# A change to a kernel

A Trainium2 kernel in raw Bass. Each change is traced through the code before it is run; then its result is given, and at the end why.

## The inputs

From the reference program:

~~~python
kernel_name = 'mk_flamingo_gated_d2_seqx_r8_30edf2'
~~~

The reference program's inputs, by name, type and shape:

~~~text
x: float32 [8, 256, 256]
ctx_1024: float32 [8, 64, 128]
g_xattn: float32 [2]
g_ffn: float32 [2]
L0_xattn_Wq: float32 [256, 2048]
L0_xattn_Wk: float32 [128, 2048]
L0_xattn_Wv: float32 [128, 2048]
L0_xattn_Wo: float32 [2048, 256]
L0_xattn_gq: float32 [128]
L0_xattn_gk: float32 [128]
L0_ffn_router_weight: float32 [64, 256]
L0_ffn_e_bias: float32 [64]
L0_ffn_w_gate: float32 [64, 256, 88]
L0_ffn_w_up: float32 [64, 256, 88]
L0_ffn_w_down: float32 [64, 88, 256]
L0_ffn_sh_gate: float32 [256, 88]
L0_ffn_sh_up: float32 [256, 88]
L0_ffn_sh_down: float32 [88, 256]
L1_xattn_Wq: float32 [256, 256]
L1_xattn_bq: float32 [256]
L1_xattn_Wk: float32 [128, 256]
L1_xattn_bk: float32 [256]
L1_xattn_Wv: float32 [128, 256]
L1_xattn_bv: float32 [256]
L1_xattn_Wkv_dca: float32 [128, 512]
L1_xattn_bkv_dca: float32 [512]
L1_xattn_qn_w: float32 [16]
L1_xattn_qn_b: float32 [16]
L1_xattn_kn_w: float32 [16]
L1_xattn_kn_b: float32 [16]
L1_xattn_kn_dca_w: float32 [16]
L1_xattn_kn_dca_b: float32 [16]
L1_xattn_Wo: float32 [256, 256]
L1_xattn_bo: float32 [256]
L1_ffn_gate_weight: float32 [8, 256]
L1_ffn_gate_up_weights: float32 [8, 352, 256]
L1_ffn_down_weights: float32 [8, 256, 176]
L1_ffn_shared_gate_up: float32 [704, 256]
L1_ffn_shared_down: float32 [256, 352]
~~~

## The kernel

This version passes the check below. Parts that the changes do not touch are left out, as marked.

~~~python
from contextlib import ExitStack
import concourse.bass as bass
from concourse import mybir
F32 = mybir.dt.float32
I32 = mybir.dt.int32
ACT = mybir.ActivationFunctionType
ALU = mybir.AluOpType
AX = mybir.AxisListType
P = 128
B, SQ, DIM = 8, 256, 256
SKV, CDIM = 64, 128
T = B * SQ
NT = T // P
G = 4
NG = NT // G
C = DIM // P
H0, D0 = 16, 128
E0, I0, K0 = 64, 88, 8
# ... lines 19 to 24 stand in the diff
FAR = 1e30
EPS0 = 1e-5
EPS1 = 1e-6
class Ring:
    def __init__(self, banks, full, free):
        self.banks, self.full, self.free = banks, full, free
    def end(self):
        return RingEnd(self)
class RingEnd:
    def __init__(self, ring):
        self.ring, self.base, self.even, self.k = ring, 0, 0, 0
    def at(self, before, each=0, i=0):
        assert each % 2 == 0
        self.base, self.even, self.k = before + each * i, before % 2, 0
# ... lines 39 to 42 left out
    def fill(self, pe):
        pos, bank = self._take()
        if not (isinstance(pos, int) and pos < len(self.ring.banks)):
            pe.wait_ge(self.ring.free, pos - len(self.ring.banks) + 1)
        return bank
    def read(self, eng):
        pos, bank = self._take()
        eng.wait_ge(self.ring.full, pos + 1)
        return bank
    def evacuated(self, eng, back=1):
        eng.wait_ge(self.ring.free, self.base + self.k - back + 1)
# ... lines 54 to 57 left out
        self.eng, self.sem, self.base, self.k = eng, sem, 0, 0
    def at(self, base):
        self.base, self.k = base, 0
    def add(self, ins):
        ins.then_inc(self.sem, 1)
        self.k += 1
        return self.k
    def wait(self, k=None):
        self.eng.wait_ge(self.sem, self.base + (self.k if k is None else k))
def flamingo(nc, a, out, stages=4):
    with ExitStack() as ctx:
        def sb(name, shape, dt=F32, scope=ctx):
            return scope.enter_context(nc.sbuf_tensor(name, shape, dt))
        def sem(name):
            return ctx.enter_context(nc.semaphore(name))
        bank = [ctx.enter_context(nc.psum_tensor(f"bank{n}", [P, 512], F32)) for n in range(8)]
        q_ring = Ring([bank[0], bank[1]], sem("q_full"), sem("q_free"))
        s_ring = Ring([bank[2], bank[3]], sem("s_full"), sem("s_free"))
        t_ring = Ring([bank[4], bank[5]], sem("t_full"), sem("t_free"))
        o_banks = [bank[6], bank[7]]
        n_bank = bank[7]
        x = sb("x", [P, NT, DIM])
# ... lines 80 to 85 stand in the diff
        stats = sb("stats", [P, G, 6])
        mv = sb("mv", [P, G, 2])
        var = sb("var", [P, G])
        rstd = sb("rstd", [P, G])
        soft = sb("soft", [P, G, 1024])
        attnT = sb("attnT", [P, 2, 8, P])
        small = sb("small", [P, G, 2, 32])
# ... lines 93 to 97 left out
        before = sb("before", [P, 8, 8])
# ... lines 99 to 103 left out
        spare = sb("spare", [P, E0])
# ... lines 105 to 107 left out
        ctx_rows = sb("ctx_rows", [P, CDIM])
        ctxT = sb("ctxT", [P, 3 * SKV])
# ... lines 110 to 127 left out
        y2_rows = sb("y2_rows", [P, 2, K0 * DIM])
        y2_sum = sb("y2_sum", [P, 2, DIM])
# ... lines 130 to 146 left out
        combine_w = sb("combine_w", [P, G, E1 + 2])
        act_v = soft[:].rearrange("p j n -> p (j n)")[:, 0:2 * FC * P].rearrange("p (b n) -> p b n", b=2)
# ... lines 149 to 176 stand in the diff
        y2 = nc.dram_tensor("y2", (K0 * T + E0 * CAP, DIM), F32, kind="Internal").ap()
        const_ready = sem("const_ready")
# ... lines 179 to 186 left out
        ctx_loaded = sem("ctx_loaded")
        dve_chain = sem("dve_chain")
        wait_done, pe_wait_done, pool_wait_done = sem("wait_done"), sem("pe_wait_done"), sem("pool_wait_done")
        ln_var = sem("ln_var")
        ln_rstd = sem("ln_rstd")
        xn_ready = sem("xn_ready")
# ... lines 193 to 199 left out
        shifted = sem("shifted")
        exp_done = sem("exp_done")
        attn_ready = sem("attn_ready")
        o_full = sem("o_full")
# ... lines 204 to 214 left out
        slot_chain = sem("slot_chain")
# ... lines 216 to 223 left out
        y2_loaded = [sem(f"y2_loaded{q}") for q in range(2)]
        y2_used = sem("y2_used")
# ... lines 226 to 239 stand in the diff
        gate_shifted = sem("gate_shifted")
        gate_exp = sem("gate_exp")
# ... lines 242 to 244 left out
        ctx_d = a["ctx_1024"].rearrange("b s c -> (b s) c")
# ... lines 246 to 248 left out
        Q2, S2, T2 = Q_PREP + Q_STEP * NG - 8, S_PREP + S_STEP * NG - 8, T_PREP + T_STEP * NG - 6
        QR, SR, TR = 2, 2, 4
# ... lines 251 to 257 stand in the diff
        @block.sync
        def _(sp):
            sp.dma_start(x[:, 0:G, :], x_d[:, 0:G, :]).then_inc(x_loaded, 16)
            sp.dma_start(ctx_rows[:], ctx_d[0:P, :]).then_inc(ctx_loaded, 16)
            sp.dma_start(wk[:], a["L0_xattn_Wk"]).then_inc(w1_loaded, 16)
# ... lines 263 to 283 left out
            for e in done1.values():
                sp.wait_ge(e, 1)
            for q in range(4):
# ... lines 287 to 303 stand in the diff
                    sp.dma_start(kn[b0 + MAIN:b0 + SKV, n, :], a["L1_xattn_kn_dca_" + name].partition_broadcast(
                        SKV - MAIN)).then_inc(w3_loaded, 16)
            sp.dma_start(ctx_rows[:], ctx_d[0:P, :]).then_inc(ctx_loaded, 16)
# ... lines 307 to 310 left out
            for q in range(4):
                sp.wait_ge(y_stored[q], 32 * NQ)
            y2_d = y2[0:K0 * T, :].rearrange("(n p k) d -> n p (k d)", p=P, k=K0)
            def load_y2(n, q):
                sp.dma_start(y2_rows[:, q], y2_d[bass.ds(n, 1)].rearrange("n p k -> p (n k)")).then_inc(
# ... lines 316 to 335 stand in the diff
            sp.wait_ge(stored, 16)
        @block.gpsimd
        def _(pool):
            pool.memset(ident[:], 0.0).then_inc(ident_zero, 1)
# ... lines 340 to 348 left out
            pool.affine_select(out=before[:], in_=before[:], compare_op=ALU.is_gt, fill=0.0,
                               base=0, pattern=[[1, 8], [-1, 8]], channel_multiplier=0).then_inc(r_const, 1)
            pool.affine_select(out=ident[:], in_=ident[:], compare_op=ALU.not_equal, fill=1.0,
                               base=0, pattern=[[-1, P]], channel_multiplier=1).then_inc(const_ready, 1)
            def inverse_root(dst, src, n, wanted, done, value):
                pool.wait_ge(wanted, value)
                pool.tensor_tensor(dst, src, neghalf[:, 0:n], ALU.pow).then_inc(done, 1)
# ... lines 356 to 390 left out
                    scatter(i, q)
# ... lines 392 to 402 stand in the diff
                            k_blocks[:, b, c], k1T[:, c, b * SKV:(b + 1) * SKV].unsqueeze(1).to_broadcast([P, 8, SKV]),
                            head_mask[:].unsqueeze(2).to_broadcast([P, 8, SKV]), ALU.mult).then_inc(k_blocks_ready, 1)
            for q in range(4):
                pool.wait_ge(y_stored[q], 32 * NQ)
            pool.memset(head_mask[:], 1.0).then_inc(mask_step, 1)
            pool.wait_ge(mask_step, 1)
            pool.affine_select(out=head_mask[:], in_=head_mask[:], compare_op=ALU.is_ge, fill=0.0, base=0,
                               pattern=[[-D1, 8]], channel_multiplier=1).then_inc(mask_step, 1)
            pool.wait_ge(mask_step, 2)
# ... lines 412 to 419 stand in the diff
        def _(dve):
            qr = q_ring.end()
            ch = Chain(dve, dve_chain)
            dve.memset(ones[:], 1.0).then_inc(const_ready, 1)
            dve.sem_inc(o_read, 2)
# ... lines 425 to 427 left out
            def layer_norm(m, eps, i=None, dst=xn):
                i = m if i is None else i
                dve.sem_inc(wait_done, 1)
                for j in range(G):
                    ch.add(dve.bn_stats(stats[:, j, :], x[:, G * i + j, :]))
                ch.wait()
                dve.sem_inc(wait_done, 1)
                for j in range(G):
                    ch.add(dve.bn_aggr(mv[:, j, :], stats[:, j, :]))
                ch.wait()
                dve.tensor_scalar(var[:], mv[:, :, 1], eps, None, ALU.add).then_inc(ln_var, 1)
                dve.wait_ge(ln_rstd, m + 1)
                for j in range(G):
                    dve.tensor_scalar(dst[:, j, 0:DIM], x[:, G * i + j, :], mv[:, j, 0:1], rstd[:, j:j + 1],
                                      ALU.subtract, ALU.mult).then_inc(xn_ready, 1)
# ... lines 443 to 487 left out
            LN_CHAIN, K_CHAIN, SOFT_CHAIN = 2 * G, 2, 4 * G
            PREP_CHAIN = LN_CHAIN + K_CHAIN
            STEP_CHAIN = LN_CHAIN + K_CHAIN + SOFT_CHAIN
# ... lines 491 to 661 left out
            def experts(i, last):
                qr.at(Q3, 4, i)
                for q in range(4):
# ... lines 665 to 674 left out
                    for e in range(2):
                        dve.tensor_scalar(y[:, q, e, :], o_banks[q % 2][:, e * DIM:(e + 1) * DIM],
                                          xg[:, q, e, bass.ds(DIM + 8 * i + 2 * q + e, 1)], None,
                                          ALU.mult).then_inc(y_ready if e else idx_ready, 1)
            first_step = 0
            experts(0, False)
# ... lines 681 to 755 stand in the diff
                    ch.add(dve.tensor_reduce(small[:, j, 1, at], v, AX.X, ALU.add))
                ch.wait()
# ... lines 758 to 825 stand in the diff
                def wide_(v):
                    return v.unsqueeze(2).to_broadcast([P, G, E1])
# ... lines 828 to 841 left out
            def products(i, j):
                for p in range(5):
                    dve.wait_ge(s_ring.free, S5 + SM * i + 5 * j + p + 1)
                    b = qr.read(dve)
                    for e in range(2):
                        at = (2 * p + e) * F1
                        ins = dve.scalar_tensor_tensor(
# ... lines 849 to 852 left out
            def mixture(i, last):
# ... lines 854 to 857 left out
                products(i, 1)
                for j in range(G):
                    if j == 2 and not last:
                        dve.wait_ge(t_ring.full, T5 + TM * i + 2)
                        layer_norm(3 * NG + i + 1, EPS0, i + 1)
                    residual(3 * NG + i, j, i, 3)
                    if j + 2 < G:
                        products(i, j + 2)
                assert last or ch.k == MIX_CHAIN, ch.k
            MIX_BASE = ATT_BASE + ATT_CHAIN * NG + LN_CHAIN + 1
            MIX_CHAIN = 5 + 6 + LN_CHAIN
            ch.at(MIX_BASE - LN_CHAIN - 1)
            ch.add(dve.memset(combine_w[:, :, E1:E1 + 2], 1.0))
            ch.wait()
            dve.wait_ge(o_read, 2 + 3 * NT)
            layer_norm(3 * NG, EPS0, 0)
            with dve.Fori(0, NG - 1) as i:
                mixture(i, False)
            mixture(NG - 1, True)
            dve.drain().then_inc(x_done, 1)
        @block.scalar
        def _(act):
            sr, tr, qr = s_ring.end(), t_ring.end(), q_ring.end()
            act.dma_start(gates[:, 0:2], a["g_xattn"].partition_broadcast(P)).then_inc(gates_loaded, 16)
# ... lines 882 to 891 left out
            def kv_evacuate(m):
                act.activation(ctxT[:, 0:P], tr.read(act)[:, 0:P], ACT.Copy).then_inc(t_ring.free, 1)
                act.activation(ctxT[:, P:P + SKV], tr.read(act)[:, 0:SKV], ACT.Copy).then_inc(t_ring.free, 1)
                for p in range(8):
                    b = sr.read(act)
                    w = vw[:, m % 2]
                    lo = w[0:SKV, :, p, :]
# ... lines 899 to 963 left out
            def experts(i, last):
                tr.at(T3 + 1, 4, i)
                sr.at(S3, 4, i)
                for q in range(4):
                    act.activation(act_g[:, q % 2, :], sr.read(act)[0:I0, 0:2 * P],
                                   ACT.Silu).then_inc(s_ring.free, 1)
# ... lines 970 to 972 left out
            transposed(0)
# ... lines 974 to 994 stand in the diff
                def attn_out(j):
                    for g in range(2):
                        act.activation(attnT[:, j % 2, 4 * g:4 * g + 4, :], tr.read(act)[:].rearrange(
                            "p (h t) -> p h t", h=4), ACT.Copy).then_inc(t_ring.free, 1)
                def context_out(j):
                    act.activation(c1T[:, j % 2], tr.read(act)[:, 0:DIM].rearrange("p (c t) -> p c t", c=C),
                                   ACT.Copy).then_inc(t_ring.free, 1)
                exponential(0)
                exponential(1)
# ... lines 1004 to 1018 stand in the diff
                for c in range(C):
                    act.activation(xnT[:, c, :], tr.read(act)[:], ACT.Copy).then_inc(t_ring.free, 1)
                for half in range(2):
# ... lines 1022 to 1045 left out
        def _(pe):
# ... lines 1047 to 1123 left out
                def transpose_attn(j):
                    pe.wait_ge(attn_ready, G * i + j + 1)
                    for g in range(2):
                        b = tr.fill(pe)
                        for k in range(4):
                            at = (4 * g + k) * P
                            mm = pe.transpose(b[:, k * P:(k + 1) * P], soft[:, j, at:at + P], ident[:])
                        mm.then_inc(t_ring.full, 1)
# ... lines 1132 to 1220 left out
            transpose_rows(0, 0)
            experts(0, False)
# ... lines 1223 to 1240 stand in the diff
                    for k in range(2):
                        j = 2 * half + k
                        for c in range(C):
# ... lines 1244 to 1260 stand in the diff
                for j in range(G):
                    for c in range(C):
# ... lines 1263 to 1268 stand in the diff
                    for g in range(2):
                        b = tr.fill(pe)
                        for k in range(4):
                            at = (4 * g + k) * P
                            mm = pe.transpose(b[:, k * P:(k + 1) * P], soft[:, j, at:at + P], ident[:])
                        mm.then_inc(t_ring.full, 1)
# ... lines 1275 to 1286 stand in the diff
                    b = tr.fill(pe)
                    for c in range(C):
                        mm = pe.transpose(b[:, c * P:(c + 1) * P], c1[:, j % 2, c * P:(c + 1) * P], ident[:])
                    mm.then_inc(t_ring.full, 1)
# ... lines 1291 to 1319 stand in the diff
                tr.at(T5, TM, i)
                transpose_xn(3 * NG + i)
                for half in range(2):
# ... lines 1323 to 1362 left out
            with pe.Fori(0, NG) as i:
# ... lines 1364 to 1370 stand in the diff
    import numpy as np
# ... lines 1372 to 1375 left out
    laid_out = {name: inputs[name] for name in _INS}
# ... lines 1377 to 1379 left out
    gu = np.asarray(inputs["L1_ffn_gate_up_weights"]).reshape(E1, 2, F1, DIM)
    shared = np.asarray(inputs["L1_ffn_shared_gate_up"]).reshape(2, 2, F1, DIM).transpose(1, 0, 2, 3)
    gu = np.concatenate([gu, shared], axis=0).reshape(5, 2, 2, F1, DIM)
# ... lines 1383 to 1388 stand in the diff
        arrays[f"in_{name}"] = v
        args[name] = nc.dram_tensor(f"in_{name}", v.shape, mybir.dt.from_np(v.dtype), kind="ExternalInput").ap()
# ... lines 1391 to 1394 left out
~~~

## The check

Each version is built for the chip and then run in the instruction-level simulator with its race detector on. The run must end, and the outputs must be finite and agree with the reference within bounds. A version can fail by a data race, a semaphore race, a deadlock, NaN or inf, wrong values, a read of memory that it has not written, or a refusal by the build. The simulator fills memory that was never written with NaN and refuses most reads of bytes that still belong to an earlier tile.

## Change 1, to the kernel above

~~~diff
--- before.py
+++ after.py
@@ -19,6 +19,7 @@
 CAP = 128
 ROW = DIM + E0
 H1, D1, MAIN = 16, 16, 48
+QK = G * H1 + H1
 E1, F1 = 8, 176
 W1 = (E1 + 2) * F1
 FC = -(-W1 // P)
@@ -80,6 +81,7 @@
         ident = sb("ident", [P, P])
         ones = sb("ones", [P, P])
         neghalf = sb("neghalf", [P, 64])
+        newton = sb("newton", [P, 80])
         gates = sb("gates", [P, 4])
         xn = sb("xn", [P, G, DIM])
         xnT = sb("xnT", [P, C, G * P])
@@ -149,28 +151,23 @@
         logits = sb("logits", [P, G * E1])
         rank_t = sb("rank_t", [P, 2, G * E1 * E1])
         gate_s = sb("gate_s", [P, 3, G * E1])
-        is_main = sb("is_main", [P, 2])
         head_mask = sb("head_mask", [P, 8])
-        kv_raw = sb("kv_raw", [P, 2, 2 * DIM])
-        k1 = sb("k1", [P, 3, H1, D1])
-        v1 = sb("v1", [P, 2, H1, D1])
-        k1_stat = sb("k1_stat", [P, 2, H1])
+        qk1 = sb("qk1", [P, QK, D1])
+        qk1_sq = sb("qk1_sq", [P, QK, D1])
+        qk1_stat = sb("qk1_stat", [P, 2, QK])
         k1T = sb("k1T", [P, C, P])
         k_blocks = sb("k_blocks", [P, 2, C, 8, SKV])
-        v_blocks = sb("v_blocks", [P, 2, 8, 2, D1])
-        q1 = sb("q1", [P, G * H1, D1])
-        q1_sq = sb("q1_sq", [P, G * H1, D1])
-        q1_stat = sb("q1_stat", [P, 2, G * H1])
+        v_blocks = sb("v_blocks", [P, 2, 2, 8, 2, D1])
         q1T = sb("q1T", [P, C, G * P])
         c1 = sb("c1", [P, 2, DIM])
         c1T = sb("c1T", [P, 2, C, P])
-        o1 = sb("o1", [P, 2, DIM])
+        ctx1T = sb("ctx1T", [P, 2, 3 * SKV])
         wq1 = sb("wq1", [P, C, DIM])
         wkv1 = sb("wkv1", [P, 2, 2 * DIM])
         wo1 = sb("wo1", [P, C, DIM])
         bq1 = sb("bq1", [P, DIM])
-        bkv1 = sb("bkv1", [P, 2, 2 * DIM])
-        bo1 = sb("bo1", [P, DIM])
+        bkv1 = sb("bkv1", [P, 2 * DIM])
+        bo1 = sb("bo1", [1, DIM])
         qn = sb("qn", [P, 2, D1])
         kn = sb("kn", [P, 2, D1])
         table = nc.dram_tensor("table", (T + 1, ROW), F32, kind="Internal").ap()
@@ -226,14 +223,13 @@
         w3_loaded = sem("w3_loaded")
         w4_loaded = sem("w4_loaded")
         mask_step = sem("mask_step")
-        masks_ready = sem("masks_ready")
-        k1_var = sem("k1_var")
-        k1_rstd = sem("k1_rstd")
+        combined = sem("combined")
+        combine_step = sem("combine_step")
         k1_ready = sem("k1_ready")
         v1_ready = sem("v1_ready")
         k_blocks_ready = sem("k_blocks_ready")
-        q1_var = sem("q1_var")
-        q1_rstd = sem("q1_rstd")
+        q1_centred = sem("q1_centred")
+        q1_squared = sem("q1_squared")
         q1_ready = sem("q1_ready")
         c1_full = sem("c1_full")
         c1_ready = sem("c1_ready")
@@ -251,7 +247,9 @@
         Q3, S3, T3 = Q2 + QR * NG, S2 + SR * NG, T2 + TR * NG + 1
         NQ = E0 // 8
         Q4, S4, T4 = Q3 + 4 * NQ, S3 + 4 * NQ, T3 + 4 * NQ
-        QA, SA, TA = 6, 8, 20
+        QA, SA, TA = 4, 8, 18
+        W3 = 8 + 2 * 6
+        TF = 6
         Q5, S5, T5 = Q4 + QA * NG, S4 + SA * NG, T4 + TA * NG
         QM, SM, TM = 20, 20, 20
         block = ctx.enter_context(nc.Block())
@@ -287,17 +285,16 @@
                 load_experts(0, q)
             for dst, src in ((wq1[:], a["L1_xattn_Wq"].rearrange("(c p) n -> p c n", p=P)),
                              (wo1[:], a["L1_xattn_Wo"].rearrange("(c p) n -> p c n", p=P)),
-                             (wkv1[:, 0, 0:DIM], a["L1_xattn_Wk"]), (wkv1[:, 0, DIM:2 * DIM], a["L1_xattn_Wv"]),
-                             (wkv1[:, 1, :], a["L1_xattn_Wkv_dca"]),
+                             (wkv1[:, 0, :], a["L1_kv_main"]), (wkv1[:, 1, :], a["L1_xattn_Wkv_dca"]),
                              (bq1[:], a["L1_xattn_bq"].partition_broadcast(P)),
-                             (bo1[:], a["L1_xattn_bo"].partition_broadcast(P)),
-                             (bkv1[:, 0, 0:DIM], a["L1_xattn_bk"].partition_broadcast(P)),
-                             (bkv1[:, 0, DIM:2 * DIM], a["L1_xattn_bv"].partition_broadcast(P)),
-                             (bkv1[:, 1, :], a["L1_xattn_bkv_dca"].partition_broadcast(P)),
+                             (bo1[:], a["L1_xattn_bo"].unsqueeze(0)),
                              (qn[:, 0, :], a["L1_xattn_qn_w"].partition_broadcast(P)),
                              (qn[:, 1, :], a["L1_xattn_qn_b"].partition_broadcast(P))):
                 sp.dma_start(dst, src).then_inc(w3_loaded, 16)
             for b0 in (0, SKV):
+                sp.dma_start(bkv1[b0:b0 + MAIN, :], a["L1_bkv_main"].partition_broadcast(MAIN)).then_inc(w3_loaded, 16)
+                sp.dma_start(bkv1[b0 + MAIN:b0 + SKV, :], a["L1_xattn_bkv_dca"].partition_broadcast(
+                    SKV - MAIN)).then_inc(w3_loaded, 16)
                 for n, name in enumerate(("w", "b")):
                     sp.dma_start(kn[b0:b0 + MAIN, n, :], a["L1_xattn_kn_" + name].partition_broadcast(MAIN)).then_inc(
                         w3_loaded, 16)
@@ -316,20 +313,26 @@
                     y2_loaded[q], 16)
             load_y2(0, 0)
             load_y2(1, 1)
+            def more_y2(i, tiles):
+                for k in range(tiles):
+                    sp.wait_ge(y2_used, G * i + k + 1)
+                    load_y2(G * i + k + 2, k % 2)
+            def next_context(i):
+                sp.wait_ge(t_ring.full, T4 + 1 if i is first_group else T4 + TF + TA * (i - 1) + 1)
+                sp.dma_start(ctx_rows[:], ctx_d[(i + 1) * P:(i + 2) * P, :] if i is first_group else
+                             ctx_d[bass.ds((i + 1) * P, P), :]).then_inc(ctx_loaded, 16)
+            first_group = 0
+            more_y2(0, G)
+            next_context(0)
             sp.dma_start(gu1[:], a["L1_gu"].rearrange("(c p) e g n -> p c e g n", p=P)).then_inc(w4_loaded, 16)
             full = (FC - 1) * P
             sp.dma_start(dn1[:, 0:FC - 1, :], a["L1_down"][0:full, :].rearrange("(f p) n -> p f n", p=P)).then_inc(
                 w4_loaded, 16)
             sp.dma_start(dn1[0:W1 - full, FC - 1, :], a["L1_down"][full:W1, :]).then_inc(w4_loaded, 16)
             sp.dma_start(gate1[:], a["L1_gateT"].rearrange("(c p) e -> p c e", p=P)).then_inc(w4_loaded, 16)
-            def more_y2(i, tiles):
-                for k in range(tiles):
-                    sp.wait_ge(y2_used, G * i + k + 1)
-                    load_y2(G * i + k + 2, k % 2)
-            with sp.Fori(0, NG - 1) as i:
+            with sp.Fori(1, NG - 1) as i:
                 more_y2(i, G)
-                sp.wait_ge(t_ring.full, T4 + TA * i + 2)
-                sp.dma_start(ctx_rows[:], ctx_d[bass.ds((i + 1) * P, P), :]).then_inc(ctx_loaded, 16)
+                next_context(i)
             more_y2(NG - 1, G - 2)
             sp.wait_ge(x_done, 1)
             sp.dma_start(out_d, x[:]).then_inc(stored, 16)
@@ -392,11 +395,21 @@
             with pool.Fori(0, NQ - 1) as i:
                 experts(i, False)
             experts(NQ - 1, True)
-            def attention(i):
-                inverse_root(rstd[:], var[:], G, ln_var, ln_rstd, 2 * NG + i + 1)
-                inverse_root(k1_stat[:, 1, :], k1_stat[:, 0, :], H1, k1_var, k1_rstd, i + 1)
-                inverse_root(q1_stat[:, 1, :], q1_stat[:, 0, :], G * H1, q1_var, q1_rstd, i + 1)
-                pool.wait_ge(t_ring.free, T4 + TA * i + 6)
+            def combine(i):
+                for j in range(G):
+                    r, base = y2_rows[:, j % 2], 4 * (G * i + j)
+                    pool.wait_ge(y2_loaded[j % 2], 16 * (2 * i + j // 2 + 1))
+                    for n, half in enumerate((4 * DIM, 2 * DIM, DIM)):
+                        pool.tensor_tensor(r[:, 0:half], r[:, 0:half], r[:, half:2 * half],
+                                           ALU.add).then_inc(combine_step, 1)
+                        pool.wait_ge(combine_step, base + n + 1)
+                    pool.sem_inc(pool_wait_done, 1)
+                    pool.tensor_scalar(r[:, 0:DIM], r[:, 0:DIM], gates[:, 2:3], None, ALU.mult).then_inc(combine_step, 1)
+                    pool.wait_ge(combine_step, base + 4)
+                    xj = x[:, G * i + j, :]
+                    pool.tensor_tensor(xj, xj, r[:, 0:DIM], ALU.add).then_inc(y2_used, 1)
+            def key_blocks(i):
+                pool.wait_ge(t_ring.free, T4 + TF - 2 + TA * i)
                 for b in range(2):
                     for c in range(C):
                         pool.tensor_tensor(
@@ -412,8 +425,12 @@
             pool.affine_select(out=head_mask[:], in_=head_mask[:], compare_op=ALU.is_ge, fill=0.0, base=D1 - 1,
                                pattern=[[D1, 8]], channel_multiplier=-1).then_inc(mask_step, 1)
             pool.wait_ge(mask_step, 3)
-            with pool.Fori(0, NG) as i:
-                attention(i)
+            pool.memset(ctx1T[:], 0.0).then_inc(mask_step, 1)
+            combine(0)
+            with pool.Fori(0, NG - 1) as i:
+                combine(i + 1)
+                key_blocks(i)
+            key_blocks(NG - 1)
             with pool.Fori(0, NG) as i:
                 inverse_root(rstd[:], var[:], G, ln_var, ln_rstd, 3 * NG + i + 1)
         @block.vector
@@ -681,75 +698,92 @@
             with dve.Fori(1, NQ - 1) as i:
                 experts(i, False)
             experts(NQ - 1, True)
-            def combine(i):
-                for j in range(G):
-                    dve.wait_ge(y2_loaded[j % 2], 16 * (2 * i + j // 2 + 1))
-                    s_ = y2_sum[:, j % 2, :]
-                    ch.add(dve.tensor_reduce(s_, y2_rows[:, j % 2].rearrange("p (k d) -> p d k", k=K0), AX.X,
-                                             ALU.add))
+            def inverse_root(y_, v, n):
+                t = newton[:, 0:n]
+                ch.add(dve.tensor_scalar(y_.bitcast(I32), v.bitcast(I32), 1, None, ALU.logical_shift_right))
+                ch.wait()
+                ch.add(dve.tensor_scalar(y_.bitcast(I32), y_.bitcast(I32), -1.0, float(0x5F3759DF), ALU.mult,
+                                         ALU.add))
+                ch.wait()
+                for _ in range(3):
+                    ch.add(dve.tensor_tensor(t, y_, y_, ALU.mult))
                     ch.wait()
-                    xj = x[:, G * i + j, :]
-                    dve.scalar_tensor_tensor(out=xj, in0=s_, scalar=gates[:, 2:3], in1=xj, op0=ALU.mult,
-                                             op1=ALU.add).then_inc(y2_used, 1)
-                dve.wait_ge(y2_used, G * (i + 1))
-            def norm_of(v, sq, stat, wanted):
-                n = v.shape[1]
-                wide_stat = stat[:, 0, :].unsqueeze(2).to_broadcast([P, n, D1])
-                ch.add(dve.tensor_reduce(stat[:, 0, :], v, AX.X, ALU.add))
-                ch.wait()
-                ch.add(dve.scalar_tensor_tensor(out=v, in0=wide_stat, scalar=-1.0 / D1, in1=v, op0=ALU.mult,
-                                                op1=ALU.add))
-                ch.wait()
-                ch.add(dve.tensor_tensor(sq, v, v, ALU.mult))
-                ch.wait()
-                ch.add(dve.tensor_reduce(stat[:, 0, :], sq, AX.X, ALU.add))
-                ch.wait()
-                dve.tensor_scalar(stat[:, 0, :], stat[:, 0, :], 1.0 / D1, EPS1, ALU.mult,
-                                  ALU.add).then_inc(wanted, 1)
-            def affine_of(v, stat, weights, ready):
-                n = v.shape[1]
-                ch.add(dve.tensor_tensor(v, v, stat[:, 1, :].unsqueeze(2).to_broadcast([P, n, D1]), ALU.mult))
-                ch.wait()
-                ch.add(dve.tensor_tensor(v, v, weights[:, 0, :].unsqueeze(1).to_broadcast([P, n, D1]), ALU.mult))
-                ch.wait()
-                dve.tensor_tensor(v, v, weights[:, 1, :].unsqueeze(1).to_broadcast([P, n, D1]),
-                                  ALU.add).then_inc(ready, 1)
+                    ch.add(dve.scalar_tensor_tensor(out=t, in0=t, scalar=-0.5, in1=v, op0=ALU.mult, op1=ALU.mult))
+                    ch.wait()
+                    ch.add(dve.scalar_tensor_tensor(out=y_, in0=t, scalar=1.5, in1=y_, op0=ALU.add, op1=ALU.mult))
+                    ch.wait()
+            ROOT_CHAIN = 11
+            def over_head(v, n=D1):
+                return v.unsqueeze(2).to_broadcast([P, v.shape[1], n])
+            def normed(i, eps):
+                dve.sem_inc(wait_done, 1)
+                for j in range(G):
+                    ch.add(dve.bn_stats(stats[:, j, :], x[:, G * i + j, :]))
+                ch.wait()
+                dve.sem_inc(wait_done, 1)
+                for j in range(G):
+                    ch.add(dve.bn_aggr(mv[:, j, :], stats[:, j, :]))
+                ch.wait()
+                ch.add(dve.tensor_scalar(var[:], mv[:, :, 1], eps, None, ALU.add))
+                ch.wait()
+                inverse_root(rstd[:], var[:], G)
+                for j in range(G):
+                    dve.tensor_scalar(xn[:, j, :], x[:, G * i + j, :], mv[:, j, 0:1], rstd[:, j:j + 1],
+                                      ALU.subtract, ALU.mult).then_inc(xn_ready, 1)
+            NORMED_CHAIN = 2 * G + 1 + ROOT_CHAIN
+            def project(i, par):
+                b = qr.read(dve)[:].rearrange("p (s h d) -> p s h d", s=2, h=H1)
+                bias = bkv1[:].rearrange("p (s h d) -> p s h d", s=2, h=H1)
+                def values(o, bt, v_):
+                    rows = slice(o * SKV, (o + 1) * SKV)
+                    return dve.tensor_tensor(
+                        v_blocks[rows, par, bt, :, o, :], v_[rows].rearrange("p (q o) d -> p q o d", o=2)[:, :, o, :],
+                        bias[rows, 1].rearrange("p (q o) d -> p q o d", o=2)[:, :, o, :], ALU.add)
+                for o in range(2):
+                    values(o, o, b[:, 1])
+                dve.tensor_tensor(qk1[:, G * H1:QK, :], b[:, 0], bias[:, 0], ALU.add).then_inc(q_ring.free, 1)
+                b = qr.read(dve)[:, 0:DIM].rearrange("p (h d) -> p h d", h=H1)
+                values(0, 1, b)
+                values(1, 0, b).then_inc(q_ring.free, 1)
+                for half in range(2):
+                    dve.tensor_tensor(
+                        qk1[:, 2 * half * H1:2 * (half + 1) * H1, :].rearrange("p (j h) d -> p j (h d)", j=2),
+                        qr.read(dve)[:].rearrange("p (j n) -> p j n", j=2),
+                        bq1[:].unsqueeze(1).to_broadcast([P, 2, DIM]), ALU.add).then_inc(q_ring.free, 1)
+            def centre(i):
+                qr.evacuated(dve)
+                ch.add(dve.tensor_reduce(qk1_stat[:, 0, :], qk1[:], AX.X, ALU.add))
+                ch.wait()
+                dve.scalar_tensor_tensor(out=qk1[:], in0=over_head(qk1_stat[:, 0, :]), scalar=-1.0 / D1, in1=qk1[:],
+                                         op0=ALU.mult, op1=ALU.add).then_inc(q1_centred, 1)
+            def scale(i):
+                dve.wait_ge(q1_squared, i + 1)
+                ch.add(dve.tensor_reduce(qk1_stat[:, 0, :], qk1_sq[:], AX.X, ALU.add))
+                ch.wait()
+                ch.add(dve.tensor_scalar(qk1_stat[:, 0, :], qk1_stat[:, 0, :], 1.0 / D1, EPS1, ALU.mult, ALU.add))
+                ch.wait()
+                inverse_root(qk1_stat[:, 1, :], qk1_stat[:, 0, :], QK)
+                k_, q_ = qk1[:, G * H1:QK, :], qk1[:, 0:G * H1, :]
+                for v, w, lo, ready in ((k_, kn, G * H1, k1_ready), (q_, qn, 0, q1_ready)):
+                    n = v.shape[1]
+                    ch.add(dve.tensor_tensor(v, v, over_head(qk1_stat[:, 1, lo:lo + n]), ALU.mult))
+                    ch.wait()
+                    ch.add(dve.tensor_tensor(v, v, w[:, 0, :].unsqueeze(1).to_broadcast([P, n, D1]), ALU.mult))
+                    ch.wait()
+                    dve.tensor_tensor(v, v, w[:, 1, :].unsqueeze(1).to_broadcast([P, n, D1]),
+                                      ALU.add).then_inc(ready, 1)
+            FRONT_CHAIN = NORMED_CHAIN + 1 + 2 + ROOT_CHAIN + 4
             SPANS = ((0, MAIN), (MAIN, SKV))
-            def kv_attention(i):
-                for swapped in range(2):
-                    for n in range(2):
-                        dve.tensor_tensor(kv_raw[:, n, :], qr.read(dve)[:], bkv1[:, n, :],
-                                          ALU.add).then_inc(q_ring.free, 1)
-                    qr.evacuated(dve)
-                    main = kv_raw[:, 0, :].rearrange("p (h s d) -> p h s d", h=H1, s=2)
-                    last = kv_raw[:, 1, :].rearrange("p (s h d) -> p h s d", h=H1, s=2)
-                    parts = ((v1[:, swapped], 1),) if swapped else ((k1[:, 0], 0), (v1[:, 0], 1))
-                    for dst, s_ in parts:
-                        ch.add(dve.tensor_scalar(k1[:, 1 + s_], main[:, :, s_, :], is_main[:, 0:1], None, ALU.mult))
-                    ch.wait()
-                    for dst, s_ in parts:
-                        ch.add(dve.scalar_tensor_tensor(out=dst, in0=last[:, :, s_, :], scalar=is_main[:, 1:2],
-                                                        in1=k1[:, 1 + s_], op0=ALU.mult, op1=ALU.add))
-                    ch.wait()
-                    if not swapped:
-                        norm_of(k1[:, 0], k1[:, 1], k1_stat, k1_var)
-                for b in range(2):
-                    for o in range(2):
-                        rows = slice(o * SKV, (o + 1) * SKV)
-                        v_ = v1[rows, b ^ o].rearrange("p (q o) d -> p q o d", o=2)[:, :, o, :]
-                        dve.tensor_copy(v_blocks[rows, b, :, o, :], v_).then_inc(v1_ready, 1)
-                dve.wait_ge(k1_rstd, i + 1)
-                affine_of(k1[:, 0], k1_stat, kn, k1_ready)
             def soft_spans(j):
                 s_ = soft[:, j, :].rearrange("p (h k) -> p h k", h=H1)
                 return [(s_[:, :, lo:hi], hi - lo, slice(n * H1, (n + 1) * H1)) for n, (lo, hi) in enumerate(SPANS)]
             def soft2_front(i, j):
+                dve.wait_ge(s_ring.free, S4 + SA * i + 2 * j + 2)
                 for v, n, at in soft_spans(j):
                     ch.add(dve.tensor_reduce(small[:, j, 0, at], v, AX.X, ALU.max))
                 ch.wait()
                 for v, n, at in soft_spans(j):
-                    mx = small[:, j, 0, at].unsqueeze(2).to_broadcast([P, H1, n])
-                    dve.tensor_tensor(v, v, mx, ALU.subtract).then_inc(shifted, 1)
+                    dve.tensor_tensor(v, v, over_head(small[:, j, 0, at], n), ALU.subtract).then_inc(shifted, 1)
             def soft2_back(i, j):
                 dve.wait_ge(exp_done, NT + G * i + j + 1)
                 for v, n, at in soft_spans(j):
@@ -758,68 +792,62 @@
                 ch.add(dve.reciprocal(small[:, j, 1, :], small[:, j, 1, :]))
                 ch.wait()
                 for v, n, at in soft_spans(j):
-                    sm = small[:, j, 1, at].unsqueeze(2).to_broadcast([P, H1, n])
-                    dve.tensor_tensor(v, v, sm, ALU.mult).then_inc(attn_ready, 1)
+                    dve.tensor_tensor(v, v, over_head(small[:, j, 1, at], n), ALU.mult).then_inc(attn_ready, 1)
             def context_out(i, j):
                 dve.wait_ge(c1_full, G * i + j + 1)
                 dve.tensor_copy(c1[:, j % 2, :], o_banks[j % 2][:, 0:DIM]).then_inc(c1_ready, 1)
             def attention_out(i, j):
                 dve.wait_ge(o_full, G * (2 * NG + i) + j + 1)
-                ch.add(dve.tensor_tensor(o1[:, j % 2, :], o_banks[j % 2][:, DIM:2 * DIM], bo1[:], ALU.add))
-                ch.wait()
                 xj = x[:, G * i + j, :]
-                dve.scalar_tensor_tensor(out=xj, in0=o1[:, j % 2, :], scalar=gates[:, 1:2], in1=xj,
+                dve.scalar_tensor_tensor(out=xj, in0=o_banks[j % 2][:, DIM:2 * DIM], scalar=gates[:, 1:2], in1=xj,
                                          op0=ALU.mult, op1=ALU.add).then_inc(o_read, 1)
-            def attention(i):
-                ch.at(ATT_BASE + ATT_CHAIN * i)
-                qr.at(Q4, QA, i)
-                combine(i)
-                layer_norm(2 * NG + i, EPS0, i)
-                kv_attention(i)
-                for half in range(2):
-                    dve.tensor_tensor(
-                        q1[:, 2 * half * H1:2 * (half + 1) * H1, :].rearrange("p (j h) d -> p j (h d)", j=2),
-                        qr.read(dve)[:].rearrange("p (j n) -> p j n", j=2),
-                        bq1[:].unsqueeze(1).to_broadcast([P, 2, DIM]), ALU.add).then_inc(q_ring.free, 1)
-                qr.evacuated(dve)
-                norm_of(q1[:], q1_sq[:], q1_stat, q1_var)
-                dve.wait_ge(q1_rstd, i + 1)
-                affine_of(q1[:], q1_stat, qn, q1_ready)
-                for j in range(G):
-                    dve.wait_ge(s_ring.free, S4 + SA * i + 2 * j + 2)
-                    soft2_front(i, j)
-                    if j:
-                        soft2_back(i, j - 1)
-                    if j == 2:
-                        context_out(i, 0)
-                    if j == 3:
-                        context_out(i, 1)
-                soft2_back(i, G - 1)
+            def attention(i, last):
+                ch.at(ATT_BASE + FRONT_CHAIN + ATT_CHAIN * i)
+                qr.at(Q4 + QA, QA, i)
+                if not last:
+                    dve.wait_ge(y2_used, G * (i + 2))
+                    normed(i + 1, EPS0)
+                soft2_front(i, 0)
+                soft2_front(i, 1)
+                soft2_back(i, 0)
+                if not last:
+                    project(i + 1, (i + 1) % 2)
+                soft2_front(i, 2)
+                soft2_back(i, 1)
+                if not last:
+                    centre(i + 1)
+                soft2_front(i, 3)
+                context_out(i, 0)
+                soft2_back(i, 2)
+                context_out(i, 1)
+                soft2_back(i, 3)
                 attention_out(i, 0)
                 context_out(i, 2)
                 attention_out(i, 1)
+                if not last:
+                    scale(i + 1)
                 context_out(i, 3)
                 attention_out(i, 2)
                 attention_out(i, 3)
-                assert ch.k == ATT_CHAIN, ch.k
-            ATT_BASE = ROUTE_BASE + ROUTE_CHAIN * NG + 4
-            ATT_CHAIN = 54
-            ch.at(ATT_BASE - 4)
+                assert last or ch.k == ATT_CHAIN, ch.k
+            ATT_BASE = ROUTE_BASE + ROUTE_CHAIN * NG + 1
+            ATT_CHAIN = FRONT_CHAIN + 5 * G
+            ch.at(ATT_BASE - 1)
             for q in range(4):
                 dve.wait_ge(y_stored[q], 32 * NQ)
-            dve.wait_ge(w3_loaded, 16 * 20)
-            ch.add(dve.tensor_scalar(is_main[:, 0:1], spare[:, 0:1], float(SKV), float(SKV), ALU.is_ge, ALU.mult))
+            dve.wait_ge(w3_loaded, 16 * W3)
             ch.add(dve.memset(v_blocks[:], 0.0))
             ch.wait()
-            ch.add(dve.tensor_tensor(is_main[:, 1:2], spare[:, 0:1], is_main[:, 0:1], ALU.subtract))
-            ch.wait()
-            ch.add(dve.tensor_scalar(is_main[:, 0:1], is_main[:, 1:2], float(MAIN), None, ALU.is_lt))
-            dve.wait_ge(slot_chain, 1)
-            dve.tensor_scalar(is_main[:, 1:2], is_main[:, 1:2], float(MAIN), None, ALU.is_ge).then_inc(masks_ready, 1)
-            ch.wait()
-            dve.wait_ge(masks_ready, 1)
-            with dve.Fori(0, NG) as i:
-                attention(i)
+            dve.wait_ge(y2_used, G)
+            normed(0, EPS0)
+            qr.at(Q4)
+            project(0, 0)
+            centre(0)
+            scale(0)
+            assert ch.k == 1 + FRONT_CHAIN
+            with dve.Fori(0, NG - 1) as i:
+                attention(i, False)
+            attention(NG - 1, True)
             def gating(i):
                 t0, t1 = rank_t[:, 0, :], rank_t[:, 1, :]
                 lg, mx, sm = gate_s[:, 0, :], gate_s[:, 1, 0:G], gate_s[:, 2, 0:G]
@@ -974,21 +1002,33 @@
             with act.Fori(0, NQ - 1) as i:
                 experts(i, False)
             experts(NQ - 1, True)
-            def attention(i):
-                sr.at(S4, SA, i)
-                tr.at(T4, TA, i)
-                act.activation(ctxT[:, 0:P], tr.read(act)[:, 0:P], ACT.Copy).then_inc(t_ring.free, 1)
-                act.activation(ctxT[:, P:P + SKV], tr.read(act)[:, 0:SKV], ACT.Copy).then_inc(t_ring.free, 1)
+            def front(i):
+                b = tr.read(act)
+                for kind, (lo, hi) in enumerate(((0, MAIN), (MAIN, SKV))):
+                    dst = ctx1T[:, kind, :].rearrange("p (b k) -> p b k", b=3)
+                    src = b[:, 0:P].rearrange("p (b k) -> p b k", b=2)
+                    act.activation(dst[:, 0:2, lo:hi], src[:, :, lo:hi], ACT.Copy)
+                    ins = act.activation(dst[:, 2, lo:hi], src[:, 0, lo:hi], ACT.Copy)
+                ins.then_inc(t_ring.free, 1)
                 for c in range(C):
                     act.activation(xnT[:, c, :], tr.read(act)[:], ACT.Copy).then_inc(t_ring.free, 1)
-                for c in range(C):
-                    act.activation(k1T[:, c, :], tr.read(act)[:, 0:P], ACT.Copy).then_inc(t_ring.free, 1)
+            def squares(i):
+                act.wait_ge(q1_centred, i + 1)
+                act.activation(qk1_sq[:], qk1[:], ACT.Square).then_inc(q1_squared, 1)
+            def scores_in(i):
+                act.activation(k1T[:], tr.read(act)[:, 0:C * P].rearrange("p (c t) -> p c t", c=C),
+                               ACT.Copy).then_inc(t_ring.free, 1)
                 for c in range(C):
                     act.activation(q1T[:, c, :], tr.read(act)[:], ACT.Copy).then_inc(t_ring.free, 1)
                 for j in range(G):
                     for c in range(C):
                         act.activation(soft[:, j, c * 512:(c + 1) * 512], sr.read(act)[:], ACT.Copy,
                                        scale=float(D1) ** -0.5).then_inc(s_ring.free, 1)
+            def attention(i, last):
+                sr.at(S4 + SA, SA, i)
+                tr.at(T4 + TF, TA, i)
+                if not last:
+                    front(i + 1)
                 def exponential(j):
                     act.wait_ge(shifted, NT + 2 * (G * i + j) + 2)
                     act.activation(soft[:, j, :], soft[:, j, :], ACT.Exp).then_inc(exp_done, 1)
@@ -1004,15 +1044,26 @@
                 attn_out(0)
                 exponential(2)
                 attn_out(1)
+                if not last:
+                    squares(i + 1)
                 exponential(3)
+                context_out(0)
                 attn_out(2)
-                context_out(0)
+                context_out(1)
                 attn_out(3)
-                context_out(1)
                 context_out(2)
                 context_out(3)
-            with act.Fori(0, NG) as i:
-                attention(i)
+                if not last:
+                    scores_in(i + 1)
+            act.wait_ge(mask_step, 4)
+            sr.at(S4)
+            tr.at(T4)
+            front(0)
+            squares(0)
+            scores_in(0)
+            with act.Fori(0, NG - 1) as i:
+                attention(i, False)
+            attention(NG - 1, True)
             def mixture(i):
                 sr.at(S5, SM, i)
                 tr.at(T5, TM, i)
@@ -1223,18 +1274,17 @@
             with pe.Fori(1, NQ - 1) as i:
                 experts(i, False)
             experts(NQ - 1, True)
-            def attention(i):
-                qr.at(Q4, QA, i)
-                sr.at(S4, SA, i)
-                tr.at(T4, TA, i)
+            def front(i):
                 pe.wait_ge(ctx_loaded, 16 * (NG + i + 1))
-                for _ in range(2):
-                    pe.transpose(tr.fill(pe)[:, 0:P], ctx_rows[:], ident[:]).then_inc(t_ring.full, 1)
+                pe.transpose(tr.fill(pe)[:, 0:P], ctx_rows[:], ident[:]).then_inc(t_ring.full, 1)
                 tr.evacuated(pe)
                 for swapped in range(2):
-                    for n in range(2):
-                        pe.matmul(qr.fill(pe)[:], ctxT[:, swapped * SKV:swapped * SKV + P], wkv1[:, n, :],
-                                  start=True, stop=True).then_inc(q_ring.full, 1)
+                    b = qr.fill(pe)[:, 0:DIM] if swapped else qr.fill(pe)[:]
+                    for kind in range(2):
+                        w = wkv1[:, kind, :]
+                        mm = pe.matmul(b, ctx1T[:, kind, swapped * SKV:swapped * SKV + P],
+                                       w[:, DIM:2 * DIM] if swapped else w, start=(kind == 0), stop=(kind == 1))
+                    mm.then_inc(q_ring.full, 1)
                 transpose_xn(2 * NG + i)
                 for half in range(2):
                     b = qr.fill(pe)
@@ -1244,17 +1294,21 @@
                             mm = pe.matmul(b[:, k * DIM:(k + 1) * DIM], xnT[:, c, j * P:(j + 1) * P], wq1[:, c, :],
                                            start=(c == 0), stop=(c == C - 1))
                     mm.then_inc(q_ring.full, 1)
+            def scores1(i):
                 pe.wait_ge(k1_ready, i + 1)
+                b = tr.fill(pe)
                 for c in range(C):
-                    pe.transpose(tr.fill(pe)[:, 0:P], k1[:, 0, 8 * c:8 * c + 8, :].rearrange("p h d -> p (h d)"),
-                                 ident[:]).then_inc(t_ring.full, 1)
+                    at = G * H1 + 8 * c
+                    mm = pe.transpose(b[:, c * P:(c + 1) * P], qk1[:, at:at + 8, :].rearrange("p h d -> p (h d)"),
+                                      ident[:])
+                mm.then_inc(t_ring.full, 1)
                 pe.wait_ge(q1_ready, i + 1)
                 for c in range(C):
                     b = tr.fill(pe)
                     for j in range(G):
                         at = j * H1 + 8 * c
                         mm = pe.transpose(b[:, j * P:(j + 1) * P],
-                                          q1[:, at:at + 8, :].rearrange("p h d -> p (h d)"), ident[:])
+                                          qk1[:, at:at + 8, :].rearrange("p h d -> p (h d)"), ident[:])
                     mm.then_inc(t_ring.full, 1)
                 tr.evacuated(pe)
                 pe.wait_ge(k_blocks_ready, 4 * (i + 1))
@@ -1263,6 +1317,12 @@
                         pe.matmul(sr.fill(pe)[:], q1T[:, c, j * P:(j + 1) * P],
                                   k_blocks[:, j // 2, c].rearrange("p h k -> p (h k)"), start=True,
                                   stop=True).then_inc(s_ring.full, 1)
+            def attention(i, last):
+                qr.at(Q4 + QA, QA, i)
+                sr.at(S4 + SA, SA, i)
+                tr.at(T4 + TF, TA, i)
+                if not last:
+                    front(i + 1)
                 place = {}
                 def transpose_attn(j):
                     pe.wait_ge(attn_ready, NT + 2 * (G * i + j) + 2)
@@ -1275,12 +1335,11 @@
                     place["a", j] = tr.k
                 def contexts(j):
                     tr.evacuated(pe, tr.k - place["a", j] + 1)
-                    if j == 0:
-                        pe.wait_ge(v1_ready, 4 * (i + 1))
                     pe.wait_ge(o_read, G * (2 * NG + i) + j + 1)
                     for p in range(8):
                         mm = pe.matmul(o_banks[j % 2][:, 32 * p:32 * (p + 1)], attnT[:, j % 2, p, :],
-                                       v_blocks[:, j // 2, p].rearrange("p o d -> p (o d)"), start=True, stop=True)
+                                       v_blocks[:, i % 2, j // 2, p].rearrange("p o d -> p (o d)"), start=True,
+                                       stop=True)
                     mm.then_inc(c1_full, 1)
                 def transpose_context(j):
                     pe.wait_ge(c1_ready, G * i + j + 1)
@@ -1291,29 +1350,37 @@
                     place["c", j] = tr.k
                 def output(j):
                     tr.evacuated(pe, tr.k - place["c", j] + 1)
+                    b = o_banks[j % 2][:, DIM:2 * DIM]
                     for c in range(C):
-                        mm = pe.matmul(o_banks[j % 2][:, DIM:2 * DIM], c1T[:, j % 2, c, :], wo1[:, c, :],
-                                       start=(c == 0), stop=(c == C - 1))
-                    mm.then_inc(o_full, 1)
+                        pe.matmul(b, c1T[:, j % 2, c, :], wo1[:, c, :], start=(c == 0), stop=False)
+                    pe.matmul(b, ones[0:1, 0:P], bo1[:], start=False, stop=True).then_inc(o_full, 1)
                 transpose_attn(0)
                 transpose_attn(1)
                 contexts(0)
+                transpose_context(0)
+                contexts(1)
                 transpose_attn(2)
-                contexts(1)
-                transpose_context(0)
-                transpose_attn(3)
                 output(0)
                 transpose_context(1)
                 contexts(2)
+                transpose_attn(3)
                 output(1)
                 transpose_context(2)
                 contexts(3)
                 output(2)
                 transpose_context(3)
                 output(3)
-            pe.wait_ge(w3_loaded, 16 * 20)
-            with pe.Fori(0, NG) as i:
-                attention(i)
+                if not last:
+                    scores1(i + 1)
+            pe.wait_ge(w3_loaded, 16 * W3)
+            qr.at(Q4)
+            sr.at(S4)
+            tr.at(T4)
+            front(0)
+            scores1(0)
+            with pe.Fori(0, NG - 1) as i:
+                attention(i, False)
+            attention(NG - 1, True)
             def mixture(i):
                 qr.at(Q5, QM, i)
                 sr.at(S5, SM, i)
@@ -1364,7 +1431,7 @@
                 mixture(i)
 _INS = ["x", "ctx_1024", "g_xattn", "g_ffn", "L0_xattn_Wq", "L0_xattn_Wk", "L0_xattn_Wv", "L0_xattn_Wo",
         "L0_xattn_gq", "L0_xattn_gk", "L0_ffn_e_bias", "L0_ffn_w_down", "L0_ffn_sh_down",
-        "L1_xattn_Wq", "L1_xattn_bq", "L1_xattn_Wk", "L1_xattn_bk", "L1_xattn_Wv", "L1_xattn_bv",
+        "L1_xattn_Wq", "L1_xattn_bq",
         "L1_xattn_Wkv_dca", "L1_xattn_bkv_dca", "L1_xattn_qn_w", "L1_xattn_qn_b", "L1_xattn_kn_w",
         "L1_xattn_kn_b", "L1_xattn_kn_dca_w", "L1_xattn_kn_dca_b", "L1_xattn_Wo", "L1_xattn_bo"]
 def kernel(**inputs):
@@ -1383,6 +1450,9 @@
     laid_out["L1_gu"] = gu.transpose(4, 0, 2, 1, 3).reshape(DIM, 5, 2, 2 * F1)
     down = np.asarray(inputs["L1_ffn_down_weights"]).transpose(0, 2, 1).reshape(E1 * F1, DIM)
     laid_out["L1_down"] = np.concatenate([down, np.asarray(inputs["L1_ffn_shared_down"]).T], axis=0)
+    for name, parts in (("L1_kv_main", ("L1_xattn_Wk", "L1_xattn_Wv")), ("L1_bkv_main", ("L1_xattn_bk", "L1_xattn_bv"))):
+        kv = np.concatenate([np.asarray(inputs[p]) for p in parts], axis=-1)
+        laid_out[name] = kv.reshape(-1, H1, 2, D1).transpose(0, 2, 1, 3).reshape(kv.shape)
     laid_out["L1_gateT"] = np.asarray(inputs["L1_ffn_gate_weight"]).T
     for name, v in laid_out.items():
         v = np.ascontiguousarray(v)
~~~

### Trace

1. The diff, hunk by hunk.
   - `QK` = 80 is added, and `newton` [P,80].
   - `is_main`, `kv_raw`, `k1`, `v1`, `q1`, `o1` go. `qk1`, `qk1_sq`, `qk1_stat`, `ctx1T` arrive, `v_blocks` gains a parity dimension, and `bkv1` and `bo1` change shape.
   - Semaphores `combined`, `combine_step`, `q1_centred`, `q1_squared` arrive; `k1_var`, `k1_rstd`, `q1_var`, `q1_rstd`, `masks_ready` go.
   - QA=4, TA=18, TF=6, W3=20.
   - SP: new weight loads; `more_y2(0, G)` and `next_context(0)` are peeled.
   - Pool: `combine` and `key_blocks` replace `attention`, which held three `inverse_root` calls.
   - DVE: own Newton root, `normed`, `project`, `centre`, `scale`, a pipelined `attention`.
   - ACT: `front`, `squares`, `scores_in`, new order. PE: `front`, `scores1`, bias by matmul, new order.
   - Host: `L1_kv_main` and `L1_bkv_main` are laid out.

2. Space. Removed or old sizes per partition: 8+4096+3072+2048+128+2048+4096+4096+512+2048+4096+1024 = 27272 bytes. New: 320+5120+5120+640+4096+1536+2048+1024 = 19904. The sum of these sizes shrinks.

3. Weight count. The first list has 8 DMAs. Each `b0` adds 2 bias loads and 4 `kn` loads, so 8+12 = 20, which equals W3. Full increments are awaited, as the Trainium skill's DMA page requires.

4. y2 traffic. Tile 4i+j sits in slot j%2 and its load is number 2i+j//2+1, matching Pool's wait. SP reloads slot k%2 after `y2_used` 4i+k+1, which comes from the last Pool read of that slot. First trip: loads 2 to 5. Trips i=1,2: loads 6 to 13. Tail: 14, 15. `combine_step` waits run base+1 to base+4, and every dependent Pool instruction waits. `x` of group i+1 is written by Pool while DVE works on group i, and DVE waits `y2_used` G*(i+2) before `normed(i+1)`. Closed.

5. t ring. `front` uses 1+2 = 3, `scores1` 1+2 = 3, giving TF=6. A steady trip has 3+8+4+3 = 18 = TA. The last trip has 12: 6+54+12 = 72 = 18*4. `key_blocks(i)` waits for T4+4+18i. For i=1 the key transpose is number 6+3+12+1 = 22. It agrees. `next_context(1)` waits T4+7, the ctx transpose of `front(1)`. It agrees.

6. q and s rings. `front` has 2+2 = 4 q positions, `scores1` 8 s positions. Bases Q4+4+4i and S4+8+8i continue properly, ending at Q5 and S5.

7. DVE chain. The root is 2+9 = 11, NORMED is 4+4+1+11 = 20, and FRONT is 20+1+2+11+4 = 38. Each j adds 2+2+1 = 5, so ATT_CHAIN = 58. The total before mixture is 1+38+3*58+20 = 1+4*58, consistent with MIX_BASE.

8. Could the new orders lock? t-ring order on PE is attn0, attn1, ctx0, attn2, ctx1, attn3, ctx2, ctx3; ACT reads the same order. ACT `exponential(2)` needs DVE `soft2_front(2)`, which comes after `project(i+1)`, whose q banks come from PE `front(i+1)`, the first work of the trip. `contexts(2)` needs `o_read` 35+4i; the initial 2 plus 32 plus `attention_out(i,0)` gives 35+4i, and DVE reaches that after `soft2_back(3)`. But PE issues `transpose_attn(3)` after `contexts(2)`: `soft2_back(3)` needs exp 3 and, through the `context_out` calls ahead of it on DVE, `contexts(0)` and `contexts(1)`, but not `contexts(2)`, so no cycle forms.

9. Buffers under overlap. `project(i+1)` overwrites `qk1` after `soft2_front(i,0)` waited on `s_ring.free`, whose matmuls follow PE's reads of `qk1`; the Trainium skill's TensorE page has MATMULs complete in program order. `v_blocks` uses the opposite parity. `ctx1T` is zeroed by Pool at `mask_step` 4, and ACT waits for 4. `ctx1T` rewriting waits on a PE transpose issued after the readers. No race is seen.

10. Bias in PSUM: `start=False` onto columns just written by the c=0 start matmul, so it accumulates. The removed DVE add is replaced.

11. The removed blocks and the semaphores that went with them. Old attention called `layer_norm(2 * NG + i, EPS0, i)`, containing `.then_inc(ln_var, 1)` and `dve.wait_ge(ln_rstd, m + 1)`. Pool's partner was `inverse_root(rstd[:], var[:], G, ln_var, ln_rstd, 2 * NG + i + 1)`. Four `ln_var` and four `ln_rstd` increments went with those. Does `normed` replace them? Its variance line is `ch.add(dve.tensor_scalar(var[:], ...))`, which increments only `dve_chain`; its root is local. No added line anywhere increments `ln_var` or `ln_rstd`.

12. Are the later waits lowered? Pool's final loop stays `inverse_root(..., ln_var, ln_rstd, 3 * NG + i + 1)`, so i=0 waits for `ln_var` >= 13. DVE's mixture opens with the unchanged `layer_norm(3 * NG, EPS0, 0)`, incrementing `ln_var` once and waiting for `ln_rstd` >= 13.

13. Values. The old layer 1 attention wanted 9 on its first trip, so layer 0 supplied 8 of each. Now `ln_var` is 8 at mixture entry and 9 after DVE's increment. Pool wants 13, so it never executes the `pow`; `ln_rstd` stays at 8 and DVE wants 13.

14. Could hidden lines supply the missing four? Hidden lines are unchanged. Four extra increments there would have satisfied the old Pool wait for 9 before the variance was written, contradicting the passing version's matched numbering. The old sequence 9 to 12 was supplied by the removed calls.

15. Consequence. DVE stops inside the first mixture layer norm, PE stops for want of `xn_ready`, ACT follows, and SP waits on `x_done`. This stall holds on every schedule. The attention before it traced clean, so no earlier failure outranks it. The forecast is that layer 1 attention finishes and the run hangs at mixture entry.

Verdict before the run: it deadlocks (chance of passing: 3 in 100).

### Result

The version deadlocked.

~~~text
DeadlockException: Deadlock detected!
simulate(): machine quiescent with 11 timeline(s) still parked — deadlock:
  Core 0: DVE waits for PL, PL waits for DVE.
  The program has branches, so an instruction said to be still to come may never run.
  Core 0: DVE is stuck at I-2265 (TensorScalarPtr, kernel.py:458): ln_rstd (Sem121) is 8 and must be >= 13. PL I-700 (TensorTensor, kernel.py:358) would add 1, but PL is stuck at it.
  Core 0: PL is stuck at I-700 (TensorTensor, kernel.py:358): ln_var (Sem120) is 9 and must be >= 13. DVE I-2557 (TensorScalarPtr, kernel.py:455) would add 1, but comes 129 instructions after I-2265, where DVE is stuck.
  Core 0: SP is stuck at I-284 (DMACopy, kernel.py:338): x_done (Sem135) is 0 and must be >= 1. DVE I-2703 (Drain, just after kernel.py:502) would add 1, but comes 219 instructions after I-2265, where DVE is stuck.
  Core 0: PE is stuck at I-6403 (FusedRegOps, just before kernel.py:1137): xn_ready (Sem122) is 48 and must be >= 52. DVE I-2265 (TensorScalarPtr, ke
~~~

## Trying a fix

Steps 11 to 13 found this fault: DVE needs `ln_rstd` 13 at 8, and Pool (PL) needs `ln_var` 13 at 9. Both sides of the mixture count must drop by `NG`; `xn_ready` 48 of 52 keeps its numbering, since `normed` still increments it.

~~~diff
--- before.py
+++ after.py
@@ -433,5 +433,5 @@
             key_blocks(NG - 1)
             with pool.Fori(0, NG) as i:
-                inverse_root(rstd[:], var[:], G, ln_var, ln_rstd, 3 * NG + i + 1)
+                inverse_root(rstd[:], var[:], G, ln_var, ln_rstd, 2 * NG + i + 1)
         @block.vector
         def _(dve):
@@ -888,5 +888,5 @@
                     if j == 2 and not last:
                         dve.wait_ge(t_ring.full, T5 + TM * i + 2)
-                        layer_norm(3 * NG + i + 1, EPS0, i + 1)
+                        layer_norm(2 * NG + i + 1, EPS0, i + 1)
                     residual(3 * NG + i, j, i, 3)
                     if j + 2 < G:
@@ -899,5 +899,5 @@
             ch.wait()
             dve.wait_ge(o_read, 2 + 3 * NT)
-            layer_norm(3 * NG, EPS0, 0)
+            layer_norm(2 * NG, EPS0, 0)
             with dve.Fori(0, NG - 1) as i:
                 mixture(i, False)
~~~

Pool now waits for `ln_var` 9 to 12 and DVE for `ln_rstd` 9 to 12, one increment each per mixture group. In `layer_norm` the argument `m` sets only that wait, because `i` is passed explicitly. No space or chain count moves, and PE still gets `xn_ready` 52. The remaining risk is a fault hidden behind the stall: the mixture and the output values have not been checked. That risk looks modest. Chance of passing: 88 in 100.

The patched version passed the check.

The pass confirms that the lowered counts release both engines, and that the mixture and outputs behind the stall are sound in the simulator; the patched version was not run on a chip. The patch cures the fault and adds no order beyond the handshake that the mixture already had. It gives up no part of the change, though the mixture still takes its root from Pool while the attention computes its own on DVE.

## Why change 1 failed

The rule comes from the code: a wait for an absolute count is met only if that many increments are issued. Before the change each layer 1 attention group gave one increment to each semaphore through `layer_norm` and Pool's `inverse_root`, so the mixture's first threshold matched the total.

A chip would hang too (not run): the Trainium skill's page on debugging hangs lists unsatisfiable semaphore waits as a cause.

The trace in hindsight. The forecast was right, and by the real cause. Steps 11 to 13 decided it, and they hold. The recount confirms 27272 and 19904 bytes, W3 = 20, 72 = 18*4 for the t ring, and 1+38+3*58+20 = 233 for the chain.

Step 14 rested on left-out lines for the layer 0 count of 8; the printed `ln_rstd` of 8 settles it. The failing run reached the mixture's layer norm with no earlier report, and the patched version passed with the new attention orders unchanged. For the simulator that settles the deadlock doubt in step 8 and the overlap doubts in step 9, and it bears out the output values too.

To carry over. When a change moves one phase off a handshake counted in absolute values, list every later phase that still waits on those semaphores. Recompute all its thresholds from the increments that remain, those in loop bodies too, or issue the missing increments.
